# A change to a kernel

A Trainium2 kernel in raw Bass. Each change is traced through the code before it is run; then its result is given, and at the end why.

## The inputs

The reference program's inputs, by name, type and shape:

~~~text
x: float32 [8, 256, 256]
ctx_2048: float32 [8, 1601, 256]
mask_BxS2_bk0: bool [8, 1601]
L0_xattn_wq: float32 [256, 2048]
L0_xattn_wk: float32 [256, 512]
L0_xattn_wv: float32 [256, 512]
L0_xattn_wo: float32 [2048, 256]
L0_xattn_wk_ctx: float32 [256, 512]
L0_xattn_wv_ctx: float32 [256, 512]
L0_xattn_q_norm_w: float32 [128]
L0_xattn_k_norm_w: float32 [128]
L0_ffn_gate: float32 [8, 256]
L0_ffn_expert_bias: float32 [8]
L0_ffn_w1: float32 [8, 128, 256]
L0_ffn_w2: float32 [8, 256, 128]
L0_ffn_w3: float32 [8, 128, 256]
L0_ffn_shared_w1: float32 [128, 256]
L0_ffn_shared_w2: float32 [256, 128]
L0_ffn_shared_w3: float32 [128, 256]
L1_ffn_router_w: float32 [256, 8]
L1_ffn_gate_w: float32 [8, 256, 512]
L1_ffn_up_w: float32 [8, 256, 512]
L1_ffn_down_w: float32 [8, 512, 256]
~~~

## The kernel

This version passes the check below. Parts that the changes do not touch are left out, as marked.

~~~python
from contextlib import ExitStack
import concourse.bass as bass
from concourse import mybir
F32 = mybir.dt.float32
F32R = mybir.dt.float32r
BF16 = mybir.dt.bfloat16
U32 = mybir.dt.uint32
U8 = mybir.dt.uint8
ALU = mybir.AluOpType
ACT = mybir.ActivationFunctionType
AX = mybir.AxisListType
P = 128
B, L, D = 8, 256, 256
T = 1601
NH, NKV, HD = 16, 4, 128
GRP = NH // NKV
DC = D // P
TOK = B * L
NT = TOK // P
# ... lines 20 to 29 left out
E1, H1 = 8, 512
HC1 = H1 // P
ESLOTS = NT + E1 - 1
def scope(ctx, nc):
    sems = []
    def sb(name, shape, dt=F32):
        return ctx.enter_context(nc.sbuf_tensor(name, shape, dt))
    def psum(name, shape, dt=F32):
        return ctx.enter_context(nc.psum_tensor(name, shape, dt))
    def sem(name):
        sems.append(ctx.enter_context(nc.semaphore(name)))
        return sems[-1]
# ... lines 42 to 80 left out
def self_projections(nc, x_sb, x_loaded, ident_loaded, half_made, w_dram, rope_dram, qw_dram, kw_dram, q_dram, k_dram, v_dram,
                     mean_var, rstd, half, ident):
    wq_d, wk_d, wv_d = w_dram
    with ExitStack() as ctx:
        sb, psum, sem = scope(ctx, nc)
        norm = norm_memory(sb, sem, "norm1")
        w_raw = sb("w1_raw", [P, DC, W1])
        w_hi = sb("w1_hi", [P, DC, W1], F32R)
        w_lo = sb("w1_lo", [P, DC, W1], F32R)
# ... lines 90 to 92 left out
        xn = sb("xn1", [P, 2, D])
        xt_hi = sb("xt1_hi", [P, 2, DC, P], F32R)
        xt_lo = sb("xt1_lo", [P, 2, DC, P], F32R)
# ... lines 96 to 108 left out
        ps_x = psum("ps_x1", [P, 512])
        tab_loaded = sem("tab_loaded")
        w_hi_done, w_lo_done = sem("w1_hi_done"), sem("w1_lo_done")
        table_ready = sem("table_ready")
        xn_ready, xt_ready = sem("xn1_ready"), sem("xt1_ready")
        xt_hi_done, xt_lo_done = sem("xt1_hi_done"), sem("xt1_lo_done")
# ... lines 115 to 123 left out
        WPIECES = W1 // 512
        w_loaded = [sem(f"w1_loaded{j}") for j in range(WPIECES)]
# ... lines 126 to 135 left out
        with nc.Block() as block:
            @block.sync
            def _(sp):
                w_rows = [w.rearrange("(c p) n -> p c n", p=P) for w in (wk_d, wv_d, wq_d)]
                for j in range(WPIECES):
                    src = w_rows[j] if j < 2 else w_rows[2][:, :, (j - 2) * 512:(j - 1) * 512]
# ... lines 142 to 154 left out
                with sp.Fori(0, NB) as i:
                    heads = [sp.snap(i * NKV + g) for g in range(NKV)]
                    for tt in range(2):
# ... lines 158 to 161 left out
                        for j in range(GRAN):
                            sp.wait_ge(copied, i * LASTG + tt * GRAN + j + 1)
                            sp.sem_inc(store_begun, 1)
                            if j == 0:
                                dst = k_dram[bass.ds(heads[0], NKV), :, (1 - tt) * P:(2 - tt) * P].rearrange("g p n -> p g n")
                            else:
                                dst = q_dram[bass.ds(heads[j - 1], 1), :, :, tt * P:tt * P + P].rearrange("a p h n -> p (a h) n")
# ... lines 169 to 224 left out
            def _(dve):
# ... lines 226 to 235 left out
                def rotate(i, f):
# ... lines 237 to 245 left out
                    src = normed[:, j, :].rearrange("p (h s d) -> p h s d", h=GRP, s=2)
                    dst = by_sin[:, j, :].rearrange("p (h s d) -> p h s d", h=GRP, s=2)
# ... lines 248 to 399 left out
def context_projections(nc, ctx_dram, wk_dram, wv_dram, kw_dram, wo_dram, q_dram, k_dram, v_dram, half, ident, casts, consts_loaded, ones_bf, operands):
# ... lines 401 to 407 left out
    W = NKV * HD
# ... lines 409 to 412 left out
    with ExitStack() as ctx:
        sb, psum, sem = scope(ctx, nc)
        w_raw = sb("w2_raw", [P, DC, 2 * W])
        w_hi = sb("w2_hi", [P, DC, 2 * W], F32R)
        w_lo = sb("w2_lo", [P, DC, 2 * W], F32R)
# ... lines 418 to 434 left out
        w_hi_done, w_lo_done = sem("w2_hi_done"), sem("w2_lo_done")
# ... lines 436 to 453 left out
        with nc.Block() as block:
# ... lines 455 to 490 left out
            def _(act):
# ... lines 492 to 496 left out
                def high_w(h):
                    cols = slice(h * 256, h * 256 + 256)
                    nc.scalar.activation(w_hi[:, :, cols], w_raw[:, :, cols], ACT.Copy).then_inc(w_hi_done, 1)
# ... lines 500 to 705 left out
    sb, _, sem = scope(ctx, nc)
# ... lines 707 to 726 left out
def attention(nc, q_dram, k_dram, v_dram, x_sb, ident, ident_bf, mask_bf, operands):
    _, _, _, kq_loaded, v_loaded, wo_hi, wo_lo, first, (kq_hi, kq_lo, vv_hi, vv_lo) = operands
    with ExitStack() as ctx:
        sb, psum, sem = scope(ctx, nc)
# ... lines 731 to 764 left out
        with nc.Block() as block:
# ... lines 766 to 940 left out
            def _(pool):
# ... lines 942 to 950 left out
                def split_kq(i, it, x):
# ... lines 952 to 955 left out
                    nc.gpsimd.tensor_tensor(lo, raw, hi.bitcast(F32), ALU.subtract).then_inc(kq_lo, 1)
                def split_v(i, it, x):
# ... lines 958 to 961 left out
                    nc.gpsimd.tensor_tensor(lo, raw, hi.bitcast(F32), ALU.subtract).then_inc(vv_lo, 1)
# ... lines 963 to 1079 left out
def moe_two_of_eight(nc, x_sb, gate_dram, bias_dram, w1_dram, w3_dram, w2_dram, sw1_dram, sw3_dram, sw2_dram,
                     mean_var, rstd, half, ident, ident_bf, iota):
    with ExitStack() as ctx:
        sb, psum, sem = scope(ctx, nc)
# ... lines 1084 to 1090 left out
        xn = sb("xn4", [P, NT, D])
        xt = sb("xt4", [P, DC, TOK])
# ... lines 1093 to 1126 left out
        w_loaded = [sem(f"w4_loaded{e}") for e in range(E0)]
        sw_loaded, gate_loaded = sem("sw4_loaded"), sem("gate4_loaded")
        w_cast = sem("w4_cast")
        xn_ready, xt_ready, xt_copied = sem("xn4s"), sem("xt4s"), sem("xt4_copied")
# ... lines 1131 to 1144 left out
        with nc.Block() as block:
            @block.sync
            def _(sp):
# ... lines 1148 to 1152 left out
                for e in range(E0):
                    for n, w in enumerate((w1_dram, w3_dram)):
                        sp.dma_start(w_raw[:, n, e, :].rearrange("p (c h) -> p c h", c=DC),
                                     w[e].rearrange("(c p) h -> p c h", p=P)).then_inc(w_loaded[e], 16)
                    sp.dma_start(w_raw[:, 2, e, :], w2_dram[e]).then_inc(w_loaded[e], 16)
            @block.gpsimd
            def _(pool):
                for part in range(NORM_PARTS):
                    norm_rstd(nc, pool, mean_var, rstd, half, norm, part)
                for e in range(E0):
                    pool.wait_ge(w_loaded[e], 16 * 3)
# ... lines 1164 to 1173 left out
                pool.wait_ge(xn_ready, NT)
# ... lines 1175 to 1179 left out
            def _(act):
                nc.scalar.preload_act_table_set("natural_log_exp_and_others")
                for g in range(PAIRS):
                    act.wait_ge(xt_ready, g + 1)
                    nc.scalar.activation(xt[:, :, g * 2 * P:(g + 1) * 2 * P].rearrange("p c (t n) -> p c t n", t=2),
                                         turned[g % 4].rearrange("p (t c n) -> p c t n", t=2, c=DC), ACT.Copy).then_inc(xt_copied, 1)
                act.wait_ge(logits, 1)
                nc.scalar.activation(score_exp[:, :, :], ps_y[:, 0, 0:NT * E0].rearrange("p (t e) -> p t e", t=NT), ACT.Exp, scale=-1.0).then_inc(score_exps, 1)
                def inputs(i, e):
# ... lines 1189 to 1191 left out
                    nc.scalar.activation(xbt[:, e % 2, :, :], ps_b[:, :].rearrange("p (c n) -> p c n", c=DC), ACT.Copy).then_inc(xbt_copied, 1)
# ... lines 1193 to 1204 left out
                def copy_h3(i, s):
# ... lines 1206 to 1208 left out
                    nc.scalar.activation(h3_bf[:, s % 2, :] if s else h3_f[:, :], ps_h3[:, :], ACT.Copy).then_inc(h3_copied, 1)
# ... lines 1210 to 1219 left out
                def last_outputs(i, h):
# ... lines 1221 to 1223 left out
                    nc.scalar.activation(y_bf[:, h, :], ps_y[:, h, :], ACT.Copy).then_inc(y_last_copied, 1)
# ... lines 1225 to 1251 left out
            def _(dve):
# ... lines 1253 to 1348 left out
                for part in range(NORM_PARTS):
# ... lines 1350 to 1352 left out
                    for t in range(part * NORM_TILES, (part + 1) * NORM_TILES):
                        nc.vector.tensor_scalar(xn[:, t, :], x_sb[:, t, :], mean_var[:, t, 0:1], rstd[:, t:t + 1],
                                                ALU.subtract, ALU.mult).then_inc(xn_ready, 1)
# ... lines 1356 to 1364 left out
            def _(pe):
                def turn(g):
                    pe.wait_ge(xn_ready, 2 * g + 2)
                    if g >= 4:
                        pe.wait_ge(xt_copied, g - 3)
# ... lines 1370 to 1373 left out
                    last.then_inc(xt_ready, 1)
                def route():
                    turn(0)
                    for g in range(PAIRS):
                        if g + 1 < PAIRS:
                            turn(g + 1)
                        pe.wait_ge(xt_copied, g + 1)
# ... lines 1381 to 1476 left out
def memory_attention(nc, x_sb, ctx_t_dram, ctx_dram, mask_dram, x_rows, rows_written, mean_var, rstd, half, ident):
# ... lines 1478 to 1484 left out
    with ExitStack() as ctx:
        sb, psum, sem = scope(ctx, nc)
# ... lines 1487 to 1496 left out
        xn = sb("xn5", [P, 2, D])
        xt_hi = sb("xt5_hi", [P, 2, DC, P], F32R)
        xt_lo = sb("xt5_lo", [P, 2, DC, P], F32R)
# ... lines 1500 to 1516 left out
        xn_ready, xt_ready, xt_hi_done, xt_lo_done = sem("xn5s"), sem("xt5s"), sem("xt5_his"), sem("xt5_los")
# ... lines 1518 to 1526 left out
        with nc.Block() as block:
            @block.sync
            def _(sp):
                def load_mask(b, j):
                    sp.dma_start(mask[:, j, :], mask_dram[bass.ds(b, 1), :]).then_inc(m_loaded[j], 16)
                def load_t(b, x):
                    lo, hi = PIECES[x]
                    sp.dma_start(raw_t[:, lo:hi, :], ctx_t_dram[bass.ds(b * CT + lo, hi - lo)].rearrange("t p c n -> p t (c n)")).then_inc(t_loaded[x], 16)
                def load_r(b, x):
                    lo, hi = PIECES[x]
                    sp.dma_start(raw_r[:, lo:hi, :], ctx_dram[bass.ds(b, 1), lo * P:hi * P, :].rearrange("a (t p) d -> p (a t) d", p=P)).then_inc(r_loaded[x], 16)
# ... lines 1538 to 1566 left out
            def _(pool):
# ... lines 1568 to 1575 left out
                def split_t(i, b, x):
# ... lines 1577 to 1580 left out
                    nc.gpsimd.tensor_tensor(t_lo[:, b % 2, lo:hi, :, :], raw_t[:, lo:hi, :].rearrange("p t (c n) -> p t c n", c=DC),
                                            t_hi[:, b % 2, lo:hi, :, :].bitcast(F32), ALU.subtract).then_inc(tl_done, 1)
                def split_r(i, b, x):
# ... lines 1584 to 1587 left out
                    nc.gpsimd.tensor_tensor(r_lo[:, b % 2, lo:hi, :], raw_r[:, lo:hi, :], r_hi[:, b % 2, lo:hi, :].bitcast(F32),
                                            ALU.subtract).then_inc(rl_done, 1)
# ... lines 1590 to 1605 left out
            def _(act):
                def split_t(i, b, x):
# ... lines 1608 to 1611 left out
                    nc.scalar.activation(t_hi[:, b % 2, lo:hi, :, :], raw_t[:, lo:hi, :].rearrange("p t (c n) -> p t c n", c=DC), ACT.Copy).then_inc(th_done, 1)
                def split_r(i, b, x):
# ... lines 1614 to 1617 left out
                    nc.scalar.activation(r_hi[:, b % 2, lo:hi, :], raw_r[:, lo:hi, :], ACT.Copy).then_inc(rh_done, 1)
# ... lines 1619 to 1628 left out
                def high(i, u, c):
# ... lines 1630 to 1634 left out
                    nc.scalar.activation(pt_hi[:, k % RINGC, 0:w], ps_t[:, k % 2, 0:w], ACT.Copy).then_inc(hi_done, 1)
                def high_x(i, v):
                    act.wait_ge(xt_ready, i * UB + v + 1)
                    if positive((i * UB + v - 1) * SL):
                        act.wait_ge(scores_ready, (i * UB + v - 1) * SL)
                    nc.scalar.activation(xt_hi[:, v % 2, :, :], ps_o[:, v % 2, D:2 * D].rearrange("p (c n) -> p c n", c=DC), ACT.Copy).then_inc(xt_hi_done, 1)
                def store_rows(i, u):
# ... lines 1642 to 1644 left out
                    act.dma_start(x_rows[bass.ds(at * P, P), :], x_sb[:, bass.ds(at, 1), :].rearrange("p a n -> p (a n)")).then_inc(rows_written, 16)
# ... lines 1646 to 1683 left out
            def _(dve):
                def normalise(i, v):
                    tile = bass.ds(i * UB + v, 1)
                    if positive(i * UB + v - 1):
                        dve.wait_ge(xt_ready, i * UB + v - 1)
                    nc.vector.tensor_scalar(xn[:, v % 2, :], x_sb[:, tile, :].rearrange("p a n -> p (a n)"),
                                            mean_var[:, tile, 0], rstd_scaled[:, tile], ALU.subtract, ALU.mult).then_inc(xn_ready, 1)
                def low_x(i, v):
                    dve.wait_ge(xt_hi_done, i * UB + v + 1)
                    if positive((i * UB + v - 1) * SL):
                        dve.wait_ge(scores_ready, (i * UB + v - 1) * SL)
                    nc.vector.tensor_tensor(xt_lo[:, v % 2, :, :], ps_o[:, v % 2, D:2 * D].rearrange("p (c n) -> p c n", c=DC),
                                            xt_hi[:, v % 2, :, :].bitcast(F32), ALU.subtract).then_inc(xt_lo_done, 1)
# ... lines 1697 to 1718 left out
                def low(i, u, c):
# ... lines 1720 to 1724 left out
                    nc.vector.tensor_tensor(pt_lo[:, k % RINGC, 0:w], ps_t[:, k % 2, 0:w], pt_hi[:, k % RINGC, 0:w].bitcast(F32),
                                            ALU.subtract).then_inc(lo_done, 1)
                def add_x(i, u):
# ... lines 1728 to 1731 left out
                    nc.vector.scalar_tensor_tensor(x_t, ps_o[:, u % 2, 0:D], inv_sum[:, u % 2:u % 2 + 1], x_t, ALU.mult, ALU.add).then_inc(x_added, 1)
                def scale_rstd(first, end):
                    dve.wait_ge(norm[-1], end)
                    tiles = slice(first * NORM_TILES, end * NORM_TILES)
                    nc.vector.tensor_scalar(rstd_scaled[:, tiles], rstd[:, tiles], float(D) ** -0.5, None, ALU.mult).then_inc(scaled, 1)
# ... lines 1737 to 1741 left out
                for x, (lo, hi) in enumerate(PIECES):
                    dve.wait_ge(th_done, x + 1)
                    nc.vector.tensor_tensor(t_lo[:, 0, lo:hi, :, :], raw_t[:, lo:hi, :].rearrange("p t (c n) -> p t c n", c=DC),
                                            t_hi[:, 0, lo:hi, :, :].bitcast(F32), ALU.subtract).then_inc(tl_done, 1)
# ... lines 1746 to 1791 left out
            def _(pe):
                def transpose_x(i, v):
                    pe.wait_ge(xn_ready, i * UB + v + 1)
                    if positive(i * UB + v - 3):
                        pe.wait_ge(x_added, i * UB + v - 3)
                    if positive(i * UB + v - 1):
                        pe.wait_ge(xt_lo_done, i * UB + v - 1)
                    for c in range(DC):
                        last = nc.tensor.transpose(ps_o[:, v % 2, D + c * P:D + c * P + P], xn[:, v % 2, c * P:c * P + P], ident[:, :])
                    last.then_inc(xt_ready, 1)
                def scores(i, n, p):
                    b = (n // 2) % 2
                    t0, t1 = 4 * p, min(4 * p + 4, CT)
                    if p == 0:
                        pe.wait_ge(xt_lo_done, i * UB + n + 1)
# ... lines 1807 to 1829 left out
                def products(i, u, c):
                    k = u * SL + c
                    b = (u // 2) % 2
                    if c == 0:
                        if u % 2 == 0:
                            pe.wait_ge(rl_done, (i * 2 + u // 2 + 1) * 4)
                        if not (isinstance(i, int) and i * UB + u + 3 > NT):
                            pe.wait_ge(xt_lo_done, i * UB + u + 3)
# ... lines 1838 to 1865 left out
                            if exists(u + 2, last):
                                scores(i, u + 2, s)
                body(0, False)
                with pe.Fori(1, LAST) as i:
                    body(i, False)
# ... lines 1871 to 1883 stand in the diff
        best_at = sb("best_at6", [P, NT, 8], U32)
        best_f = sb("best_f6", [P, NT])
        onehot = sb("onehot6", [P, NT, E1])
        onehot_bf = sb("onehot6_bf", [P, NT, E1], BF16)
        upto = sb("upto6", [P, E1, E1])
        share = sb("share6", [P, E1])
        share_int = sb("share6_int", [P, E1])
        slots = sb("slots6", [P, E1])
        slots_upto = sb("slots_upto6", [P, E1, E1])
        end = sb("end6", [P, E1])
        first_slot = sb("first_slot6", [P, E1])
        first_row = sb("first_row6", [P, E1])
        row = sb("row6", [P, NT, E1])
        own_row = sb("own_row6", [P, NT, E1])
# ... lines 1898 to 1906 left out
        facts = sb("facts6", [P, NT, FACTS, ESLOTS])
        holds = sb("holds6", [P, ESLOTS])
        beyond = sb("beyond6", [P, ESLOTS])
        passed = sb("passed6", [P, ESLOTS, E1])
        passed_n = sb("passed_n6", [P, ESLOTS])
        passed_min = sb("passed_min6", [P, ESLOTS])
        ps_t = psum("ps_t6", [P, 2, 512])
        ps_l = psum("ps_l6", [P, NT * E1])
        ps_n = psum("ps_n6", [P, (NT + 1) * E1])
        ps_f = psum("ps_f6", [P, FACTS * ESLOTS])
        router_loaded, upto_ready, tokens_made = sem("router6_loaded"), sem("upto6s"), sem("tokens6_made")
        xn_ready, xt_ready, xt_copied, logits, scored = sem("xn6s"), sem("xt6s"), sem("xt6_copied"), sem("logits6"), sem("scored6")
        choice_begun, maxed, indexed, idx_f = sem("choice6_begun"), sem("best6s"), sem("best6_at"), sem("best6_f")
        own_set, is_own, is_own_bf, counted = sem("own6s"), sem("onehot6s"), sem("onehot6_bfs"), sem("counted6")
        shared, share_rounded, slots_ready, upto_slots, ends = sem("share6s"), sem("share6_ints"), sem("slots6s"), sem("slots_upto6s"), sem("end6s")
        first_slots, first_rows, rows, own_rows, places = sem("first_slot6s"), sem("first_row6s"), sem("row6s"), sem("own_row6s"), sem("place6s")
        slot_parts, slot_rounded, slot_ready, lanes = sem("slot_part6s"), sem("slot_int6s"), sem("slot6s"), sem("lane6s")
# ... lines 1924 to 1941 stand in the diff
                        if part + 1 < NORM_PARTS:
                            norm_mean_var(nc, dve, x_sb, mean_var, norm, part + 1)
                        dve.wait_ge(norm[-1], part + 1)
                    nc.vector.tensor_scalar(xn[:, t, :], x_sb[:, t, :], mean_var[:, t, 0:1], rstd[:, t:t + 1], ALU.subtract, ALU.mult).then_inc(xn_ready, 1)
                dve.wait_ge(tokens_made, 1)
                for n, src in enumerate((token[:, :], mean_var[:, :, 0], rstd[:, :])):
                    nc.vector.tensor_copy(own[:, :, n], src).then_inc(own_set, 1)
# ... lines 1949 to 1960 left out
                nc.vector.tensor_tensor(onehot[:, :, :], iota[:, 0:E1].unsqueeze(1).to_broadcast([P, NT, E1]),
                                        best_f[:, :].unsqueeze(2).to_broadcast([P, NT, E1]), ALU.is_equal).then_inc(is_own, 1)
# ... lines 1963 to 1965 left out
                nc.vector.tensor_scalar(share[:, :], ps_n[:, NT * E1:], 1.0 / P, (P - 1) / (2 * P), ALU.mult, ALU.add).then_inc(shared, 1)
# ... lines 1967 to 1969 left out
                nc.vector.tensor_scalar(slots[:, :], share_int[:, :], TO_INT, None, ALU.subtract).then_inc(slots_ready, 1)
                dve.wait_ge(slots_ready, 1)
                dve.wait_ge(upto_ready, 1)
                nc.vector.tensor_tensor(slots_upto[:, :, :], upto[:, :, :], slots[:, :].unsqueeze(1).to_broadcast([P, E1, E1]), ALU.mult).then_inc(upto_slots, 1)
# ... lines 1974 to 1976 left out
                nc.vector.tensor_tensor(first_slot[:, :], end[:, :], slots[:, :], ALU.subtract).then_inc(first_slots, 1)
# ... lines 1978 to 1980 left out
                nc.vector.tensor_tensor(row[:, :, :], ps_n[:, 0:NT * E1].rearrange("p (t e) -> p t e", t=NT),
                                        first_row[:, :].unsqueeze(1).to_broadcast([P, NT, E1]), ALU.add).then_inc(rows, 1)
# ... lines 1983 to 1987 left out
                nc.vector.tensor_scalar(slot_part[:, :], place[:, :], 1.0 / P, (P - 1) / (2 * P), ALU.mult, ALU.subtract).then_inc(slot_parts, 1)
# ... lines 1989 to 1991 left out
                nc.vector.tensor_scalar(slot[:, :], slot_int[:, :], TO_INT, None, ALU.subtract).then_inc(slot_ready, 1)
                dve.wait_ge(slot_ready, 1)
                nc.vector.scalar_tensor_tensor(lane[:, :], slot[:, :], -float(P), place[:, :], ALU.mult, ALU.add).then_inc(lanes, 1)
                nc.vector.tensor_tensor(in_slot[:, :, :], iota[:, 0:ESLOTS].unsqueeze(1).to_broadcast([P, NT, ESLOTS]),
                                        slot[:, :].unsqueeze(2).to_broadcast([P, NT, ESLOTS]), ALU.is_equal).then_inc(in_slots, 1)
                dve.wait_ge(in_slots, 1)
                dve.wait_ge(own_set, FACTS)
                nc.vector.tensor_tensor(facts[:, :, :, :], in_slot[:, :, :].unsqueeze(2).to_broadcast([P, NT, FACTS, ESLOTS]),
                                        own[:, :, :].unsqueeze(3).to_broadcast([P, NT, FACTS, ESLOTS]), ALU.mult).then_inc(facts_ready, 1)
                dve.wait_ge(lanes, 1)
                for part in range(NORM_PARTS):
                    tiles = slice(part * NORM_TILES, (part + 1) * NORM_TILES)
                    nc.vector.tensor_tensor(in_lane[:, tiles, :], iota[:, :].unsqueeze(1).to_broadcast([P, NORM_TILES, P]),
                                            lane[:, tiles].unsqueeze(2).to_broadcast([P, NORM_TILES, P]), ALU.is_equal).then_inc(in_lanes, 1)
                nc.vector.tensor_tensor(passed[:, :, :], iota[:, 0:ESLOTS].unsqueeze(2).to_broadcast([P, ESLOTS, E1]),
                                        end[:, :].unsqueeze(1).to_broadcast([P, ESLOTS, E1]), ALU.is_ge).then_inc(compared, 1)
                dve.wait_ge(compared, 1)
                nc.vector.tensor_reduce(passed_n[:, :], passed[:, :, :], AX.X, ALU.add).then_inc(passed_s, 1)
                dve.wait_ge(passed_s, 1)
# ... lines 2011 to 2016 stand in the diff
                nc.vector.tensor_scalar(read_at[:, :], fact[:, 0, :], 1.0, 0.0, ALU.subtract, ALU.max).then_inc(at_ready, 1)
                nc.vector.tensor_scalar(beyond[:, :], fact[:, 0, :], 0.0, float(2 * TOK), ALU.is_equal, ALU.mult).then_inc(beyond_ready, 1)
                dve.wait_ge(beyond_ready, 1)
                nc.vector.tensor_tensor(holds[:, :], beyond[:, :], fact[:, 0, :], ALU.add).then_inc(holds_ready, 1)
                dve.wait_ge(holds_ready, 1)
                nc.vector.tensor_scalar(write_at[:, :], holds[:, :], 1.0, None, ALU.subtract).then_inc(at_ready, 1)
# ... lines 2023 to 2025 left out
            def _(pe):
                pe.wait_ge(router_loaded, 16)
                def turn(g):
                    pe.wait_ge(xn_ready, 2 * g + 2)
                    if g >= 2:
                        pe.wait_ge(xt_copied, g - 1)
                    for t in range(2):
                        for c in range(DC):
                            last = nc.tensor.transpose(ps_t[:, g % 2, (t * DC + c) * P:(t * DC + c + 1) * P], xn[:, 2 * g + t, c * P:c * P + P], ident[:, :])
                    last.then_inc(xt_ready, 1)
                turn(0)
                for g in range(NT // 2):
                    if g + 1 < NT // 2:
                        turn(g + 1)
                    pe.wait_ge(xt_copied, g + 1)
                    for t in range(2):
                        for c in range(DC):
                            last = nc.tensor.matmul(ps_l[:, (2 * g + t) * E1:(2 * g + t + 1) * E1], xt[:, g % 2, (t * DC + c) * P:(t * DC + c + 1) * P],
# ... lines 2044 to 2046 left out
                nc.tensor.matmul(ps_n[:, 0:NT * E1], upper_bf[:, :], onehot_bf[:, :, :].rearrange("p t e -> p (t e)"), start=True, stop=False, skip_group_check=True)
                for t in range(NT):
                    last = nc.tensor.matmul(ps_n[:, (t + 1) * E1:].rearrange("p (n e) -> p n e", e=E1), ones_bf[:, :],
                                            onehot_bf[:, t:t + 1, :].to_broadcast([P, NT - t, E1]), start=False, stop=t == NT - 1, skip_group_check=True)
# ... lines 2051 to 2056 left out
                last.then_inc(held, 1)
            @block.scalar
            def _(act):
                for g in range(NT // 2):
                    act.wait_ge(xt_ready, g + 1)
# ... lines 2062 to 2075 stand in the diff
    with ExitStack() as ctx:
# ... lines 2077 to 2083 stand in the diff
        ht = sb("ht7", [P, HC1, P])
        made = sb("made7", [P, RING, D])
        ps_x = psum("ps_x7", [P, 512])
        ps_g = psum("ps_g7", [P, 512])
        ps_u = psum("ps_u7", [P, 512])
        ps_h = psum("ps_h7", [P, 512])
# ... lines 2090 to 2096 stand in the diff
            @block.gpsimd
            def _(pool):
                def gather(s):
                    nc.gpsimd.indirect_dma_start(xg[:, s % RING, :], None, x_rows,
                                                 bass.IndirectOffsetOnAxis(ap=read_at[:, s:s + 1], axis=0)).then_inc(gathered[s % RING], 16)
                pool.wait_ge(rows_written[0], rows_written[1])
                for s in range(LEAD):
                    gather(s)
                for s in range(ESLOTS):
                    pool.wait_ge(made_ready, s + 1)
                    nc.gpsimd.indirect_dma_start(out_rows, bass.IndirectOffsetOnAxis(ap=write_at[:, s:s + 1], axis=0), made[:, s % RING, :], None,
                                                 bounds_check=TOK - 1, oob_is_err=False).then_inc(written[s % RING], 16)
                    if s + LEAD < ESLOTS:
                        gather(s + LEAD)
                for j in range(RING):
                    pool.wait_ge(written[j], 16 * ((ESLOTS + RING - 1 - j) // RING))
            @block.tensor
            def _(pe):
# ... lines 2115 to 2134 stand in the diff
                    if s >= 1:
                        pe.wait_ge(ht_copied, s)
                    for c in range(HC1):
                        last = nc.tensor.transpose(ps_h[:, c * P:c * P + P], hid[:, c * P:c * P + P], ident[:, :])
                    last.then_inc(ht_ready, 1)
                def output(s, e):
                    pe.wait_ge(ht_copied, s + 1)
                    if s >= 2:
                        pe.wait_ge(made_ready, s - 1)
                    for c in range(HC1):
                        last = nc.tensor.matmul(ps_y[:, s % 2, 0:D], ht[:, c, :], down_w[:, bass.ds(e, 1), c, :].rearrange("p a n -> p (a n)"),
                                                start=c == 0, stop=c == HC1 - 1)
                    last.then_inc(y_done, 1)
# ... lines 2148 to 2153 stand in the diff
                for s in range(ESLOTS):
                    e = expert(s)
                    if s + 2 < ESLOTS:
                        e_ahead = expert(s + 2)
                        turn_x(s + 2)
                    output(s, e)
                    if s + 1 < ESLOTS:
                        turn_h(s + 1)
                    if s + 2 < ESLOTS:
# ... lines 2163 to 2186 stand in the diff
                    dve.wait_ge(gathered[s % RING], 16 * (s // RING + 1))
                    if s >= 2:
# ... lines 2189 to 2194 stand in the diff
                        dve.wait_ge(written[s % RING], 16 * (s // RING))
                    nc.vector.scalar_tensor_tensor(made[:, s % RING, :], ps_y[:, s % 2, 0:D], fact[:, 3, s:s + 1], xg[:, s % RING, :],
# ... lines 2197 to 2202 stand in the diff
                    dve.wait_ge(silu_ready, s + 1)
                    dve.wait_ge(up_done, s + 1)
                    if s >= 1:
                        dve.wait_ge(ht_ready, s)
                    nc.vector.tensor_tensor(hid[:, :], ps_u[:, :], silu[:, :], ALU.mult).then_inc(hid_ready, 1)
                    if s + 2 < ESLOTS:
                        normalise(s + 2)
                    dve.wait_ge(ht_ready, s + 1)
# ... lines 2211 to 2216 stand in the diff
def program(nc, x_dram, ctx_dram, ctx_t_dram, mask_dram, wq, wk, wv, wo, wk_ctx, wv_ctx, q_norm_w, k_norm_w,
            gate, expert_bias, w1, w3, w2, sw1, sw3, sw2, router_w, gate_w, up_w, down_w,
            ident_dram, iota_dram, upper_dram, causal_dram, rope_dram, out_dram):
    q_dram = nc.dram_tensor("q_scratch", (BG, P, GRP, L), F32).ap()
    k_dram = nc.dram_tensor("k_scratch", (BG, P, NK), F32).ap()
    v_dram = nc.dram_tensor("v_scratch", (BG, P, KB, HD), F32).ap()
    x_rows = nc.dram_tensor("x_rows_scratch", (TOK, D), F32).ap()
    with ExitStack() as ctx:
        sb, _, sem = scope(ctx, nc)
        x_sb = sb("x_sb", [P, NT, D])
        ident = sb("ident", [P, P])
        ident_bf = sb("ident_bf", [P, P], BF16)
        iota = sb("iota", [P, P])
        upper_bf = sb("upper_bf", [P, P], BF16)
        ones_bf = sb("ones_bf", [P, P], BF16)
        causal_bf = sb("causal_bf", [P, P], BF16)
        half = sb("half", [P, 64])
        mean_var = sb("mean_var", [P, NT, 2])
        rstd = sb("rstd", [P, NT])
# ... lines 2236 to 2238 left out
        with nc.Block() as block:
            @block.sync
            def _(sp):
                sp.dma_start(ident[:, :], ident_dram).then_inc(ident_loaded, 16)
                sp.dma_start(x_sb[:, :, :], x_dram.rearrange("b (t p) d -> p (b t) d", p=P)).then_inc(x_loaded, 16)
                for dst, src in ((iota, iota_dram), (upper, upper_dram), (causal, causal_dram)):
                    sp.dma_start(dst[:, :], src).then_inc(consts_loaded, 16)
            @block.vector
            def _(dve):
                nc.vector.memset(half[:, :], -0.5).then_inc(half_made, 1)
        self_projections(nc, x_sb, x_loaded, ident_loaded, half_made, (wq, wk, wv), rope_dram, q_norm_w, k_norm_w, q_dram, k_dram, v_dram, mean_var, rstd, half, ident)
        with ExitStack() as attention_ctx:
            operands = attention_operands(attention_ctx, nc)
            context_projections(nc, ctx_t_dram, wk_ctx, wv_ctx, k_norm_w, wo, q_dram, k_dram, v_dram, half, ident,
                                ((ident_bf, ident), (upper_bf, upper), (causal_bf, causal)), (consts_loaded, 48), ones_bf, operands)
            attention(nc, q_dram, k_dram, v_dram, x_sb, ident, ident_bf, causal_bf, operands)
        moe_two_of_eight(nc, x_sb, gate, expert_bias, w1, w3, w2, sw1, sw3, sw2, mean_var, rstd, half, ident, ident_bf, iota)
        rows_written = sem("rows_written")
# ... lines 2257 to 2272 stand in the diff
    import numpy as np
    import concourse.bacc as bacc
    from concourse.bass_utils import run_bass_kernel_spmd
    context = np.zeros((B, TP, D), np.float32)
    context[:, :T] = np.asarray(ctx_2048)
# ... lines 2278 to 2281 left out
    arrays = [
# ... lines 2283 to 2289 left out
        ("router_w", L1_ffn_router_w), ("gate_w", L1_ffn_gate_w), ("up_w", L1_ffn_up_w), ("down_w", L1_ffn_down_w),
        ("ident", np.eye(P, dtype=np.float32)), ("iota", np.tile(np.arange(P, dtype=np.float32), (P, 1))),
# ... lines 2292 to 2302 left out
~~~

## The check

Each version is built for the chip and then run in the instruction-level simulator with its race detector on. The run must end, and the outputs must be finite and agree with the reference within bounds. A version can fail by a data race, a semaphore race, a deadlock, NaN or inf, wrong values, a read of memory that it has not written, or a refusal by the build. The simulator fills memory that was never written with NaN and refuses most reads of bytes that still belong to an earlier tile.

## Change 1, to the kernel above

~~~diff
--- before.py
+++ after.py
@@ -1871,13 +1871,13 @@
                 body(LAST, True)
 TO_INT = 1.5 * 2.0 ** 23
 FACTS = 4
-def route_to_slots(nc, x_sb, router_dram, weights_dram, weights, w_loaded, mean_var, rstd, half, ident, upper_bf, ones_bf, iota,
+def route_to_slots(nc, x_sb, router_dram, weights_dram, weights, weights_hi, down_loaded, w_split, rows_written, mean_var, rstd, half, ident, upper_bf, ones_bf, iota,
                    read_at, write_at, fact, expert_of):
     with ExitStack() as ctx:
         sb, psum, sem = scope(ctx, nc)
         norm = norm_memory(sb, sem, "norm4")
         router = sb("router6", [P, DC, E1])
-        xn = sb("xn6", [P, NT, D])
+        xn = x_sb
         xt = sb("xt6", [P, 2, 2 * DC * P])
         score = sb("score6", [P, NT, E1])
         best = sb("best6", [P, NT, 8])
@@ -1924,18 +1924,26 @@
         in_slots, facts_ready, in_lanes, held = sem("in_slot6s"), sem("facts6s"), sem("in_lane6s"), sem("held6")
         fact_ready, beyond_ready, holds_ready, at_ready = sem("fact6s"), sem("beyond6s"), sem("holds6s"), sem("at6s")
         compared, passed_s, passed_max, table_ready = sem("passed6s"), sem("passed_n6s"), sem("passed_min6s"), sem("expert_of6")
+        w_loaded = [sem("gate6_loaded"), sem("up6_loaded"), down_loaded]
+        w_hi_done = sem("w6_hi_done")
+        LATE = E1 // 2
+        def low_w(engine, vector, n):
+            m, e = divmod(n, E1)
+            engine.wait_ge(w_hi_done, n + 1)
+            vector.tensor_tensor(weights[m][:, e, :, :].bitcast(F32R), weights[m][:, e, :, :], weights_hi[m][:, e, :, :].bitcast(F32), ALU.subtract).then_inc(w_split, 1)
         with nc.Block() as block:
             @block.sync
             def _(sp):
                 sp.dma_start(router[:, :, :], router_dram.rearrange("(c p) e -> p c e", p=P)).then_inc(router_loaded, 16)
-                for dst, src in zip(weights, weights_dram):
-                    sp.dma_start(dst[:, :, :, :], src.rearrange("e (c p) n -> p e c n", p=P)).then_inc(w_loaded, 16)
+                for dst, src, loaded in zip(weights, weights_dram, w_loaded):
+                    sp.dma_start(dst[:, :, :, :], src.rearrange("e (c p) n -> p e c n", p=P)).then_inc(loaded, 16)
             @block.vector
             def _(dve):
                 by_row = iota[:, 0:E1].unsqueeze(2).to_broadcast([P, E1, E1])
                 by_col = iota[:, 0:E1].unsqueeze(1).to_broadcast([P, E1, E1])
                 nc.vector.tensor_tensor(upto[:, :, :], by_col, by_row, ALU.is_le).then_inc(upto_ready, 1)
                 norm_mean_var(nc, dve, x_sb, mean_var, norm, 0)
+                dve.wait_ge(rows_written[0], rows_written[1])
                 for t in range(NT):
                     if t % NORM_TILES == 0:
                         part = t // NORM_TILES
@@ -2011,6 +2019,8 @@
                 nc.vector.tensor_scalar(passed_min[:, :], passed_n[:, :], float(E1 - 1), None, ALU.min).then_inc(passed_max, 1)
                 dve.wait_ge(passed_max, 1)
                 nc.vector.tensor_copy(expert_of[:, :], passed_min[:, :]).then_inc(table_ready, 1)
+                for n in range(2 * E1 - LATE, 2 * E1):
+                    low_w(dve, nc.vector, n)
                 dve.wait_ge(held, 1)
                 nc.vector.tensor_copy(fact[:, :, :], ps_f[:, :].rearrange("p (n s) -> p n s", n=FACTS)).then_inc(fact_ready, 1)
                 dve.wait_ge(fact_ready, 1)
@@ -2062,14 +2072,22 @@
                     if g >= 2:
                         act.wait_ge(logits, g - 1)
                     nc.scalar.activation(xt[:, g % 2, :], ps_t[:, g % 2, :], ACT.Copy).then_inc(xt_copied, 1)
+                def high_w(m):
+                    act.wait_ge(w_loaded[m], 16)
+                    for e in range(E1):
+                        nc.scalar.activation(weights_hi[m][:, e, :, :], weights[m][:, e, :, :], ACT.Copy).then_inc(w_hi_done, 1)
                 act.wait_ge(logits, NT // 2)
                 nc.scalar.activation(score[:, :, :], ps_l[:, :].rearrange("p (t e) -> p t e", t=NT), ACT.Sigmoid).then_inc(scored, 1)
+                high_w(0)
+                high_w(1)
             @block.gpsimd
             def _(pool):
                 nc.gpsimd.iota(token[:, :], [[P, NT]], base=1, channel_multiplier=1, allow_small_or_imprecise_dtypes=True).then_inc(tokens_made, 1)
                 for part in range(NORM_PARTS):
                     norm_rstd(nc, pool, mean_var, rstd, half, norm, part)
-def moe_slots(nc, x_rows, rows_written, weights, out_rows, ident, read_at, write_at, fact, expert_of, w_loaded):
+                for n in range(2 * E1 - LATE):
+                    low_w(pool, nc.gpsimd, n)
+def moe_slots(nc, x_rows, rows_written, weights, out_rows, ident, read_at, write_at, fact, expert_of, w_loaded, w_split):
     gate_w, up_w, down_w = weights
     RING = 6
     LEAD = RING
@@ -2077,7 +2095,8 @@
         sb, psum, sem = scope(ctx, nc)
         xg = sb("xg7", [P, RING, D])
         xn = sb("xn7", [P, 2, D])
-        xt = sb("xt7", [P, 2, DC, P])
+        xt_hi = sb("xt7_hi", [P, 2, DC, P], F32R)
+        xt_lo = sb("xt7_lo", [P, 2, DC, P], F32R)
         sig = sb("sig7", [P, H1])
         silu = sb("silu7", [P, H1])
         hid = sb("hid7", [P, H1])
@@ -2090,7 +2109,7 @@
         ps_y = psum("ps_y7", [P, 2, 512])
         gathered = [sem(f"gathered7_{j}") for j in range(RING)]
         written = [sem(f"written7_{j}") for j in range(RING)]
-        xn_ready, xt_ready, xt_copied, gate_done, up_done = sem("xn7s"), sem("xt7s"), sem("xt7_copied"), sem("gate7"), sem("up7")
+        xn_ready, xt_ready, xt_hi_done, xt_lo_done, gate_done, up_done = sem("xn7s"), sem("xt7s"), sem("xt7_his"), sem("xt7_los"), sem("gate7"), sem("up7")
         sig_ready, silu_ready, hid_ready, ht_ready, ht_copied = sem("sig7s"), sem("silu7s"), sem("hid7s"), sem("ht7s"), sem("ht7_copied")
         y_done, made_ready = sem("y7s"), sem("made7s")
         with nc.Block() as block:
@@ -2115,20 +2134,24 @@
                 def turn_x(s):
                     pe.wait_ge(xn_ready, s + 1)
                     if s >= 1:
-                        pe.wait_ge(xt_copied, s)
+                        pe.wait_ge(xt_lo_done, s)
                     for c in range(DC):
                         last = nc.tensor.transpose(ps_x[:, c * P:c * P + P], xn[:, s % 2, c * P:c * P + P], ident[:, :])
                     last.then_inc(xt_ready, 1)
                 def expert(s):
                     return pe.value_load(expert_of[0:1, s:s + 1], min_val=0, max_val=E1 - 1)
                 def hidden(s, e):
-                    pe.wait_ge(xt_copied, s + 1)
+                    pe.wait_ge(xt_lo_done, s + 1)
                     if s >= 1:
                         pe.wait_ge(hid_ready, s)
                     for ps, w, done in ((ps_g, gate_w, gate_done), (ps_u, up_w, up_done)):
                         for c in range(DC):
-                            last = nc.tensor.matmul(ps[:, :], xt[:, s % 2, c, :], w[:, bass.ds(e, 1), c, :].rearrange("p a n -> p (a n)"),
-                                                    start=c == 0, stop=c == DC - 1)
+                            x_hi, x_lo = xt_hi[:, s % 2, c, :], xt_lo[:, s % 2, c, :]
+                            w_hi = w[0][:, bass.ds(e, 1), c, :].rearrange("p a n -> p (a n)")
+                            w_lo = w[1][:, bass.ds(e, 1), c, :].rearrange("p a n -> p (a n)").bitcast(F32R)
+                            nc.tensor.matmul(ps[:, :], x_hi, w_hi, start=c == 0, stop=False)
+                            nc.tensor.matmul(ps[:, :], x_hi, w_lo, start=False, stop=False)
+                            last = nc.tensor.matmul(ps[:, :], x_lo, w_hi, start=False, stop=c == DC - 1)
                         last.then_inc(done, 1)
                 def turn_h(s):
                     pe.wait_ge(hid_ready, s + 1)
@@ -2148,6 +2171,7 @@
                 turn_x(0)
                 turn_x(1)
                 pe.wait_ge(w_loaded[0], w_loaded[1])
+                pe.wait_ge(w_split[0], w_split[1])
                 hidden(0, expert(0))
                 turn_h(0)
                 hidden(1, expert(1))
@@ -2163,24 +2187,24 @@
                         hidden(s + 2, e_ahead)
             @block.scalar
             def _(act):
-                def copy_x(s):
+                def high_x(s):
                     act.wait_ge(xt_ready, s + 1)
                     if s >= 2:
                         act.wait_ge(up_done, s - 1)
-                    nc.scalar.activation(xt[:, s % 2, :, :], ps_x[:, 0:D].rearrange("p (c n) -> p c n", c=DC), ACT.Copy).then_inc(xt_copied, 1)
+                    nc.scalar.activation(xt_hi[:, s % 2, :, :], ps_x[:, 0:D].rearrange("p (c n) -> p c n", c=DC), ACT.Copy).then_inc(xt_hi_done, 1)
                 def squash(s):
                     act.wait_ge(gate_done, s + 1)
                     if s >= 1:
                         act.wait_ge(silu_ready, s)
                     nc.scalar.activation(sig[:, :], ps_g[:, :], ACT.Sigmoid).then_inc(sig_ready, 1)
-                copy_x(0)
-                copy_x(1)
+                high_x(0)
+                high_x(1)
                 squash(0)
                 for s in range(ESLOTS):
                     if s + 1 < ESLOTS:
                         squash(s + 1)
                     if s + 2 < ESLOTS:
-                        copy_x(s + 2)
+                        high_x(s + 2)
             @block.vector
             def _(dve):
                 def normalise(s):
@@ -2189,6 +2213,12 @@
                         dve.wait_ge(xt_ready, s - 1)
                     nc.vector.tensor_scalar(xn[:, s % 2, :], xg[:, s % RING, :], fact[:, 1, s:s + 1], fact[:, 2, s:s + 1],
                                             ALU.subtract, ALU.mult).then_inc(xn_ready, 1)
+                def low_x(s):
+                    dve.wait_ge(xt_hi_done, s + 1)
+                    if s >= 2:
+                        dve.wait_ge(up_done, s - 1)
+                    nc.vector.tensor_tensor(xt_lo[:, s % 2, :, :], ps_x[:, 0:D].rearrange("p (c n) -> p c n", c=DC),
+                                            xt_hi[:, s % 2, :, :].bitcast(F32), ALU.subtract).then_inc(xt_lo_done, 1)
                 def finish(s):
                     dve.wait_ge(y_done, s + 1)
                     if s >= RING:
@@ -2197,6 +2227,8 @@
                                                    ALU.mult, ALU.add).then_inc(made_ready, 1)
                 normalise(0)
                 normalise(1)
+                low_x(0)
+                low_x(1)
                 for s in range(ESLOTS):
                     dve.wait_ge(sig_ready, s + 1)
                     nc.vector.tensor_tensor(silu[:, :], ps_g[:, :], sig[:, :], ALU.mult).then_inc(silu_ready, 1)
@@ -2211,6 +2243,8 @@
                     if s >= 1:
                         dve.wait_ge(y_done, s)
                     nc.vector.tensor_copy(ht[:, :, :], ps_h[:, :].rearrange("p (c n) -> p c n", c=HC1)).then_inc(ht_copied, 1)
+                    if s + 2 < ESLOTS:
+                        low_x(s + 2)
                     if s >= 1:
                         finish(s - 1)
                 finish(ESLOTS - 1)
@@ -2257,16 +2291,18 @@
         memory_attention(nc, x_sb, ctx_t_dram, ctx_dram, mask_dram, x_rows, rows_written, mean_var, rstd, half, ident)
         gate_sb = sb("gate_w", [P, E1, DC, H1])
         up_sb = sb("up_w", [P, E1, DC, H1])
+        gate_hi = sb("gate_hi", [P, E1, DC, H1], F32R)
+        up_hi = sb("up_hi", [P, E1, DC, H1], F32R)
         down_sb = sb("down_w", [P, E1, HC1, D])
         read_at = sb("read_at", [P, ESLOTS], U32)
         write_at = sb("write_at", [P, ESLOTS], U32)
         fact = sb("fact", [P, FACTS, ESLOTS])
         expert_of = sb("expert_of", [P, ESLOTS], U32)
-        w_loaded = sem("w6_loaded")
-        route_to_slots(nc, x_sb, router_w, (gate_w, up_w, down_w), (gate_sb, up_sb, down_sb), w_loaded, mean_var, rstd, half, ident, upper_bf, ones_bf, iota,
+        down_loaded, w_split = sem("down6_loaded"), sem("w6_split")
+        route_to_slots(nc, x_sb, router_w, (gate_w, up_w, down_w), (gate_sb, up_sb, down_sb), (gate_hi, up_hi), down_loaded, w_split, (rows_written, 16 * NT), mean_var, rstd, half, ident, upper_bf, ones_bf, iota,
                        read_at, write_at, fact, expert_of)
-        moe_slots(nc, x_rows, (rows_written, 16 * NT), (gate_sb, up_sb, down_sb), out_dram.rearrange("b l d -> (b l) d"),
-                  ident, read_at, write_at, fact, expert_of, (w_loaded, 3 * 16))
+        moe_slots(nc, x_rows, (rows_written, 16 * NT), ((gate_hi, gate_sb), (up_hi, up_sb), down_sb), out_dram.rearrange("b l d -> (b l) d"),
+                  ident, read_at, write_at, fact, expert_of, (down_loaded, 16), (w_split, 2 * E1))
 def kernel(x, ctx_2048, mask_BxS2_bk0, L0_xattn_wq, L0_xattn_wk, L0_xattn_wv, L0_xattn_wo, L0_xattn_wk_ctx, L0_xattn_wv_ctx,
            L0_xattn_q_norm_w, L0_xattn_k_norm_w, L0_ffn_gate, L0_ffn_expert_bias, L0_ffn_w1, L0_ffn_w2, L0_ffn_w3,
            L0_ffn_shared_w1, L0_ffn_shared_w2, L0_ffn_shared_w3, L1_ffn_router_w, L1_ffn_gate_w, L1_ffn_up_w, L1_ffn_down_w):
~~~

### Trace

1. Hunks in order.
- `route_to_slots` gains `weights_hi`, `down_loaded`, `w_split`, `rows_written`; `xn` becomes `x_sb`.
- Three load semaphores, `w_hi_done`, `LATE` = 4, `low_w` writing the residual in place over `weights[m]` as F32R.
- The weight DMAs increment one semaphore each.
- DVE waits for `rows_written` before normalising.
- DVE runs `low_w` for n = 12..15.
- ACT `high_w(0)`, `high_w(1)` write `weights_hi`; Pool runs `low_w` for n = 0..11; `moe_slots` gains `w_split`.
- `xt7` becomes `xt7_hi`, `xt7_lo` (F32R); `xt_copied` becomes `xt_hi_done`, `xt_lo_done`.
- `turn_x`, `hidden` wait on `xt_lo_done`; three matmuls per chunk into `ps_g`, `ps_u`.
- PE waits for `w_split`; `copy_x` becomes `high_x`; DVE `low_x` reads `ps_x`, `xt_hi`.
- `program` allocates `gate_hi`, `up_hi` and passes `(down_loaded, 16)`, `(w_split, 16)`.

2. SBUF space, per partition. Constants: NT = 16, DC = 2, HC1 = 4, ESLOTS = 23. `gate_w`, `up_w`, `gate_hi`, `up_hi` are 8·2·512·4 = 32768 bytes each and `down_w` is 8·4·256·4 = 32768, together 163840. `x_sb` is 16384. Printed constants: `ident` 512, `iota` 512, four bf16 tiles 1024, `half` 256, `mean_var` 128, `rstd` 64, slot tables 644, together 3140. The persistent sum is 183364. The Trainium skill, "SBUF — State Buffer", gives about 208 KiB usable after the descriptor scratch, leaving about 29,500.
- Routing: `xt6` 4096, `facts6` 16·4·23·4 = 5888, `in_lane` 16·128 elements (8192 if fp32), `in_slot` 1472, seven small [NT, 8] tiles about 3300, `passed6` 736, others about 2300. About 26000; the fp32 `upper` and `causal` add about 1024. The declarations at lines 1898 to 1906 and 2236 to 2238 are left out, so the byte total cannot be formed; the estimate leaves roughly 2.4 KiB.
- `moe_slots`: `xg7` 6144, `made7` 6144, `xn7`, `xt7_hi`, `xt7_lo`, `sig7`, `silu7`, `hid7`, `ht7` 2048 each = 14336; sum 26624. With 183364 and 1024 that is 211012, which is about 1,800 under about 212,800. It fits narrowly on the printed lines.

3. `xn = x_sb` in place. `tensor_scalar(xn[:, t, :], x_sb[:, t, :], ...)` overwrites tile t. The stores `store_rows` read `x_sb` by DMA and increment `rows_written` by 16 each; `dve.wait_ge(rows_written[0], rows_written[1])` demands 256, all sixteen, so that read is closed. `norm_mean_var(..., part + 1)` reads other tiles than part's. The statistics of part p are read before its writes: `dve.wait_ge(norm[-1], part + 1)` follows Pool's `norm_rstd`, which consumes them; the bodies are left out. `moe_slots` gathers from `x_rows`, not `x_sb`, so the residual in `finish` uses unnormalised rows. A wait at 256 occurs on DVE and later on Pool, both at the full count.

4. Weight split. `high_w(m)` waits `w_loaded[m]` at 16, one DMA per semaphore. ACT increments `w_hi_done` 1..8 for gate, 9..16 for up, a single engine. `low_w` n = 0 gives m = 0, e = 0, wait 1; n = 11 gives m = 1, e = 3, wait 12; n = 12 on DVE gives m = 1, e = 4, wait 13; n = 15 gives e = 7, wait 16. Each wait covers ACT's read of `weights[m][:, e]` (overwritten here) and its write of `weights_hi`. The `weights[m][:, e]` pieces are disjoint between Pool and DVE. `w_split` has two incrementers, and the only wait is at 16 = 12 + 4, the total, so no partial count is ambiguous.

5. Can routing deadlock? ACT issues `scored` before `high_w`, and `high_w` depends only on DMAs. DVE's `low_w` sits before `dve.wait_ge(held, 1)`; `held` needs `facts_ready` and `in_lanes`, incremented earlier in DVE's stream. Pool's `low_w` comes after all `norm_rstd`. No cycle forms. `down_loaded` lives in `program`'s scope and is awaited at 16 by PE before any `output`.

6. Operand legality. Pool `low_w` touches SBUF only and issues a compute op, as `split_kq` does with an F32R output. New here: the destination is an F32 tensor viewed `.bitcast(F32R)`, and the matmul reads `w[1]...bitcast(F32R)` at a register offset. The last writer of those bytes writes under the F32R view, the DMA before it under F32. Whether the builder objects to a DMA-written tensor feeding an F32R matmul, the Trainium skill does not say; this stays open. Matmul shapes: stationary [128, 128], moving [128, 512], output one full bank, both operands F32R.

7. Bank `ps_x`. PE `turn_x(s)` writes, ACT `high_x(s)` reads after `xt_ready` ≥ s+1, DVE `low_x(s)` reads after `xt_hi_done` ≥ s+1, and `turn_x(s+1)` waits `xt_lo_done` ≥ s+1. For s = 0: 1, 1, 1; s = 10: 11, 11, 11; s = 22 has no successor. The Trainium skill, "PSUM — Partial Sum Buffer", forbids even two engines reading one bank together; `high_x(s+1)` needs `xt_ready` ≥ s+2, which follows `low_x(s)`, so the three engines take strict turns.

8. Slots `xt_hi`, `xt_lo`. `high_x(s)` and `low_x(s)` overwrite slot s % 2 after `up_done` ≥ s−1, the end of `hidden(s−2)`; the Trainium skill, "TensorE: Matmul & The Clock Gate", states matmuls complete in program order, so the last increment covers all twelve. DVE's read of `xt_hi` in `low_x(s−2)` precedes `hidden(s−2)` through `xt_lo_done` ≥ s−1. Both reuses close.

9. Deadlock in `moe_slots`? Prologue: `normalise(0)`, `normalise(1)`, `turn_x(0)`, `high_x(0)`, `low_x(0)`, `turn_x(1)`, `high_x(1)`, `low_x(1)`, then `hidden(0)`. PE's `turn_h(0)` needs `hid_ready` 1, from DVE trip 0, which needs only `squash(0)` and `up_done` 1.
- Trip s on PE: `turn_x(s+2)` needs `normalise(s+2)` (DVE trip s, before the `ht` copy) and `low_x(s+1)` (end of DVE trip s−1, or prologue). `output(s)` needs the `ht` copy of trip s, which waits `y_done` ≥ s, given in PE trip s−1.
- `low_x(s+2)` needs `high_x(s+2)`. ACT first runs `squash(s+1)`, needing `gate_done` s+2 from `hidden(s+1)` in PE trip s−1 and `silu_ready` s+1 from DVE trip s; then `xt_ready` s+3 from `turn_x(s+2)`, which heads PE trip s. All precede.
- `turn_h(s+1)` needs DVE trip s+1, after `low_x(s+2)` and `finish(s−1)`; neither waits on `turn_h(s+1)`. `output(s)` waits `made_ready` ≥ s−1, `finish(s−2)` in DVE trip s−1.
- s = 20 issues index 22, the last; totals reach 23 on both counters.

10. Values. `start=c == 0` only on the first of six matmuls per bank; the sum is hi·hi + hi·lo + lo·hi, dropping only lo·lo. `w[0]` is `gate_hi`, `w[1]` the residual, matching `program`'s tuples; `down_w` stays fp32.

11. Weighing. No race, ambiguous wait or cycle appeared. The riskiest new access is the in-place overwrite of `x_sb`, closed by `dve.wait_ge(rows_written[0], rows_written[1])`, then the in-place residual, closed by `engine.wait_ge(w_hi_done, n + 1)`. The remaining risks are both refusals at build: SBUF within about 2 KiB of the limit, and the F32R view of step 6. Neither is shown by the printed lines. The version is expected to pass.

Verdict before the run: it passes the check (chance of passing: 62 in 100).

### Result

The version passed the check. It also gave the right result on a Trainium2 chip.

## Why change 1 passed

A near version failed with a data race:

~~~text
RaceCondition: Single-core race (core 0)
WRITE(x_sb) without proper synchronization with prior op READ(x_sb) that updates rows_written to 16, but this WRITE only waited on rows_written >= 0. The prior op is SDMA packets on HWDGE queue of Activation (qActDynamicHW) engines 0,1,2,3,4,5,6,7,8,9,10,11,12,13,14,15 (#52 on engine 0).
Prior Instruction I-40670 : ACT DMACopy out=[dt.float32@x_rows_scratch_set:[[256, 128], [1, 256]]] in=[dt.float32@x_sb_set:[[4096, 128], [1, 256]]] queue=qActDynamicHW mode=Copy oob_is_err=True cce_op=AluOpType.bypass single_packet=False ant_dge_precooked=True  update:S[rows_written]+=16
[cut]
~~~

From that version to this one:

~~~diff
--- before.py
+++ after.py
@@ -1872,5 +1872,5 @@
 TO_INT = 1.5 * 2.0 ** 23
 FACTS = 4
-def route_to_slots(nc, x_sb, router_dram, weights_dram, weights, weights_hi, down_loaded, w_split, mean_var, rstd, half, ident, upper_bf, ones_bf, iota,
+def route_to_slots(nc, x_sb, router_dram, weights_dram, weights, weights_hi, down_loaded, w_split, rows_written, mean_var, rstd, half, ident, upper_bf, ones_bf, iota,
                    read_at, write_at, fact, expert_of):
     with ExitStack() as ctx:
@@ -1944,4 +1944,5 @@
                 nc.vector.tensor_tensor(upto[:, :, :], by_col, by_row, ALU.is_le).then_inc(upto_ready, 1)
                 norm_mean_var(nc, dve, x_sb, mean_var, norm, 0)
+                dve.wait_ge(rows_written[0], rows_written[1])
                 for t in range(NT):
                     if t % NORM_TILES == 0:
@@ -2299,5 +2300,5 @@
         expert_of = sb("expert_of", [P, ESLOTS], U32)
         down_loaded, w_split = sem("down6_loaded"), sem("w6_split")
-        route_to_slots(nc, x_sb, router_w, (gate_w, up_w, down_w), (gate_sb, up_sb, down_sb), (gate_hi, up_hi), down_loaded, w_split, mean_var, rstd, half, ident, upper_bf, ones_bf, iota,
+        route_to_slots(nc, x_sb, router_w, (gate_w, up_w, down_w), (gate_sb, up_sb, down_sb), (gate_hi, up_hi), down_loaded, w_split, (rows_written, 16 * NT), mean_var, rstd, half, ident, upper_bf, ones_bf, iota,
                        read_at, write_at, fact, expert_of)
         moe_slots(nc, x_rows, (rows_written, 16 * NT), ((gate_hi, gate_sb), (up_hi, up_sb), down_sb), out_dram.rearrange("b l d -> (b l) d"),
~~~

The most fragile place is `xn = x_sb`. The normalising `tensor_scalar(xn[:, t, :], x_sb[:, t, :], ...)` now overwrites the tiles that `store_rows` in `memory_attention` reads by DMA into `x_rows`. The kernel before the change wrote a separate `xn6` and only read `x_sb` here, so it needed no such order.

The line that keeps it right is `dve.wait_ge(rows_written[0], rows_written[1])`, called with `(rows_written, 16 * NT)`, that is 256: sixteen stores of 16 each. The rule comes from the Trainium skill, "DMA: Bandwidth & Descriptors": a DMA is known to be finished only when its full completion increment has arrived, and with several DMAs on one semaphore a partial count can be filled by another DMA. The total of 256 covers every store.

The near version lacks that wait. Its message names I-40670, the ACT DMA from `x_sb_set` to `x_rows_scratch_set` that takes `rows_written` to 16, against a write of `x_sb` that waited only on `rows_written >= 0`. The writing instruction is cut; it is likely the first in-place `tensor_scalar`. On a chip, normalised values could then reach `x_rows` and spoil the gathered rows (not run).

The trace in hindsight. Step 3 decided it: it named the DMA read in `store_rows` and the wait at 256 that closes it. The sums of step 2 stand: `ident_bf`, `upper_bf`, `ones_bf` and `causal_bf` make 1024 bytes, and `read_at`, `write_at`, `expert_of` at 92 each with `fact` at 368 make 644. Step 2 rested on left-out declarations, guessing `in_lane` and `upper`, `causal` as fp32. Step 3 rested on the unprinted bodies of `norm_mean_var` and `norm_rstd`. The result settles both open doubts: the SBUF total fits, and the build accepts the F32R view of step 6.

To carry over. When a change makes a buffer an alias of a longer-lived tensor and writes it in place, list the earlier DMAs that read that tensor, also in previous blocks, and check that the writer is ordered after their completion, as here by its wait for the full completion count.
